# A change to a kernel

A Trainium2 kernel in raw Bass. Each change is traced through the code before it is run; then its result is given, and at the end why.

## The inputs

The reference program's inputs, by name, type and shape:

~~~text
L0_attn_x: float32 [4, 512, 1024]
L0_attn_Wq: float32 [4096, 1024]
L0_attn_Wk: float32 [1024, 1024]
L0_attn_Wv: float32 [1024, 1024]
L0_attn_Wo: float32 [1024, 4096]
L0_attn_q_norm_w: float32 [128]
L0_attn_k_norm_w: float32 [128]
L0_ffn_lora_A: float32 [8, 16, 1024]
L0_ffn_lora_B: float32 [8, 1024, 16]
L0_ffn_W: float32 [1024, 1024]
L0_ffn_bias: float32 [1024]
L0_ffn_lora_weights: float32 [8]
~~~

## The kernel

This version passes the check below. Parts that the changes do not touch are left out, as marked.

~~~python
from contextlib import ExitStack
import concourse.bass as bass
from concourse import mybir
ALU = mybir.AluOpType
ACT = mybir.ActivationFunctionType
F32 = mybir.dt.float32
F32R = mybir.dt.float32r
P = 128
BATCH, S, D = 4, 512, 1024
H, HKV, HD = 32, 8, 128
G = H // HKV
NT = S // P
NK = D // P
TILE = 1024
# ... lines 15 to 18 left out
KV, Q01, Q23 = 0, 1, 2
PROJ = [[(Q23, t) for t in range(4)],
        [(KV, 0), (KV, 1), (KV, 2)],
        [(KV, 3), (Q01, 0), (Q01, 1)],
        [(Q01, 2), (Q01, 3)]]
P_AT = [P * i * (i + 1) // 2 for i in range(NT)]
PT_AT = [sum(S - P * m for m in range(k)) for k in range(NT)]
SLOT2 = 2
SLOT3 = 3
# ... lines 28 to 33 stand in the diff
        self.n = b * HKV + g
# ... lines 35 to 41 stand in the diff
    def gate(self, c):
# ... lines 43 to 49 stand in the diff
            return ctx.enter_context(nc.sbuf_tensor(name, shape, dt))
        def ps(name):
            return ctx.enter_context(nc.psum_tensor(name, [P, 512], F32))
        def sem(name):
            return ctx.enter_context(nc.semaphore(name))
        weff = nc.dram_tensor("weff", [NK, P, TILE], F32).ap()
        gate_dram = nc.dram_tensor("gate_dram", [NK, P, S], F32).ap()
        xtok = sb("xtok", [P, NT, D])
        xn_hi, xn_lo = sb("xn_hi", [P, NK, S], F32R), sb("xn_lo", [P, NK, S], F32R)
        acc = sb("acc", [P, NK, S])
        stage_a, stage_b = sb("stage_a", [P, 2, TILE]), sb("stage_b", [P, 2, TILE])
        wa_hi, wa_lo = sb("wa_hi", [P, 2, 2 * TILE], F32R), sb("wa_lo", [P, 2, 2 * TILE], F32R)
        wb_hi, wb_lo = sb("wb_hi", [P, 2, TILE], F32R), sb("wb_lo", [P, 2, TILE], F32R)
# ... lines 63 to 66 left out
        prob = sb("prob", [P, PW])
        pT_hi, pT_lo = sb("pT_hi", [P, PW], F32R), sb("pT_lo", [P, PW], F32R)
        bias_sb = sb("bias_sb", [P, 2, S])
        o_hi, o_lo = sb("o_hi", [P, 2, 2, S], F32R), sb("o_lo", [P, 2, 2, S], F32R)
        g_buf, x_buf = sb("g_buf", [P, 2, S]), sb("x_buf", [P, 2, S])
# ... lines 72 to 78 stand in the diff
        var_x, rinv_x, tmp_x, lnv_x = (sb(n, [P, NT]) for n in ("var_x", "rinv_x", "tmp_x", "lnv_x"))
        negmax, rowsum, rs_inv = (sb(n, [P, NT]) for n in ("negmax", "rowsum", "rs_inv"))
        bn = sb("bn", [P, NT, 12])
        mv = sb("mv", [P, NT, 2])
        proj_ps = [ps("proj0"), ps("proj1")]
        sc_ps = [ps("sc0"), ps("sc1")]
        tr_ps = [ps("tr0"), ps("tr1"), ps("tr2")]
        ot_ps = ps("ot")
        const_in = sem("const_in")
# ... lines 88 to 96 stand in the diff
        a_done = sem("a_done")
        out_done = sem("out_done")
        gate_done = sem("gate_done")
        s_done = sem("s_done")
        tr_done = sem("tr_done")
        pv_done = sem("pv_done")
        weff_done = sem("weff_done")
        a_free = sem("a_free")
        wa_hi_done, wb_hi_done = sem("wa_hi_done"), sem("wb_hi_done")
        exp_done = sem("exp_done")
        tr_hi = sem("tr_hi")
        ot_hi = sem("ot_hi")
        v_hi_done = sem("v_hi_done")
        ln_done, r0_done = sem("ln_done"), sem("r0_done")
# ... lines 111 to 116 stand in the diff
        fin_step, fin_done = sem("fin_step"), sem("fin_done")
        scored = sem("scored")
        rs_ready = sem("rs_ready")
        prob_ready = sem("prob_ready")
        tr_free = sem("tr_free")
# ... lines 122 to 124 left out
        var_ready = sem("var_ready")
        newton = sem("newton")
# ... lines 127 to 133 stand in the diff
        ln_stat, ln_newton, ln_ready = sem("ln_stat"), sem("ln_newton"), sem("ln_ready")
# ... lines 135 to 141 stand in the diff
            gate_at.append(buf[:, 0:S])
            x_at.append(buf[:, S:2 * S])
        gate_at.append(x_buf[:, 1, :])
        x_at.append(g_buf[:, 0, :])
        def wait_alone(eng, semaphore, value):
            eng.wait_ge(semaphore, value)
            eng.nop().then_inc(passed, 1)
        block = ctx.enter_context(nc.Block())
        @block.sync
        def _(sp):
            sp.nop().then_inc(gate_out[0], 16)
# ... lines 153 to 167 stand in the diff
                    sp.dma_start(stage_a[:, half, :], wa[dram * 2 + half]).then_inc(a_in[half], 16)
            def load_b(src, slot, free):
                sp.wait_ge(wb_ready, free)
                sp.dma_start(stage_b[:, slot, :], src).then_inc(b_in[slot], 16)
            def store_gate(b8, c):
# ... lines 173 to 202 stand in the diff
                sp.dma_start(x_at[c], xT[bass.ds(b8 + c, 1)].rearrange("o p n -> (o p) n")
                             ).then_inc(fin_in[c], 16)
# ... lines 205 to 216 stand in the diff
                             ).then_inc(x_in, 16)
                load_b(weff[3], 1, b40 + 4)
                load_b(weff[4], 0, b40 + 5)
                load_a(pos, 3, 3)
                store_gate(b8, 0)
                load_b(weff[5], 1, b40 + 6)
                store_gate(b8, 1)
                load_b(wo[0], 0, b40 + 7)
                load_a(pos, 4, 4)
                store_gate(b8, 2)
# ... lines 227 to 232 left out
                with sp.Fori(0, 3) as pair:
                    for h in range(2):
                        g = sp.snap(pair * 2 + (1 + h))
                        p, f = Pos(sp, b, g), sp.snap(b * 40 + g * 4)
                        load_b(wo[g * 4 - 1], 1, f + 6)
                        load_a(p, 3, g * 3 + 3)
                        load_b(wo[g * 4], 0, f + 7)
                        load_a(p, 4, g * 3 + 4)
                        load_b(wo[g * 4 + 1], 1, f + 8)
# ... lines 242 to 248 stand in the diff
                load_a(p, 4, 1)
                load_b(weff[7], 1, b40 + 36)
                load_b(wo[28], 0, b40 + 37)
                load_b(wo[29], 1, b40 + 38)
                load_result(stored, b8, 0, (v_ready, p.at(1, 1)))
# ... lines 254 to 257 left out
                load_result(stored, b8, 2, (tr_done, p.tb(10) + 1))
                load_result(stored, b8, 3, (tr_done, p.tb(22) + 1))
                for c in range(4, NK):
                    load_result(stored, b8, c)
                for c in range(NK):
# ... lines 263 to 272 stand in the diff
            pe.nop().then_inc(gate_done, GATE_LEAD)
            pe.nop().then_inc(pv_done, 1)
            before = [None, None]
            turn = [0]
            def proj_bank(release):
                n = turn[0] % 2
                if before[n] is not None:
                    pe.wait_ge(*before[n])
                before[n] = release
                turn[0] += 1
                return proj_ps[n]
            def three(out, hi_l, lo_l, hi_r, lo_r, first, last):
                pe.matmul(out, hi_l, hi_r, start=first, stop=False)
                pe.matmul(out, hi_l, lo_r, start=False, stop=False)
                return pe.matmul(out, lo_l, hi_r, start=False, stop=last)
            def project(pos, tile, t):
                slot = tile_slot(pos, tile)
                bank = proj_bank((a_free, pos.at(12, 4 * tile + t + 1 + 1)))
                if t == 0:
                    pe.wait_ge(wa_ready, pos.at(6, 2 * tile + 2 + SLOT2))
                for k in range(NK):
                    cols = slice(t * P, t * P + P)
                    w = slice(k * 256, k * 256 + 256)
                    mm = three(bank[:, 0:256], xn_hi[:, k, cols], xn_lo[:, k, cols],
                               wa_hi[:, slot, w], wa_lo[:, slot, w], k == 0, k == NK - 1)
                mm.then_inc(a_done, 1)
            def gate(pos, c, slot, pieces):
                bank = proj_bank((gate_free, pos.gate(c + 1)))
                pe.wait_ge(wb_ready, pieces)
                for k in range(NK):
                    w = slice(k * P, k * P + P)
                    mm = three(bank[:], wb_hi[:, slot, w], wb_lo[:, slot, w],
                               xn_hi[:, k, :], xn_lo[:, k, :], k == 0, k == NK - 1)
                mm.then_inc(gate_done, 1)
            def out_proj(pos, j, pair, slot, chunks):
                for c in chunks:
                    bank = proj_bank((out_free, pos.out(j, c + 1 + SLOT2)))
                    for hh in range(2):
                        w = slice(hh * 512 + c * P, hh * 512 + c * P + P)
                        mm = three(bank[:], wb_hi[:, slot, w], wb_lo[:, slot, w],
                                   o_hi[:, pair, hh, :], o_lo[:, pair, hh, :], hh == 0, hh == 1)
                    mm.then_inc(out_done, 1)
# ... lines 315 to 321 left out
            def attend(k):
                w = slice(PT_AT[k], PT_AT[k] + S - P * k)
                mm = three(ot_ps[:, P * k:S], v_hi[:, k, :], v_lo[:, k, :],
                           pT_hi[:, w], pT_lo[:, w], k == 0, k == NT - 1)
                if k == NT - 1:
                    mm.then_inc(pv_done, 1)
            def attend_ready(pos, j, before_bank):
                pe.wait_ge(tr_free, pos.tb(before_bank) + (1 + SLOT3))
                pe.wait_ge(ot_free, pos.at(4, j + 1))
            def turn_bank(pos, c):
                pe.wait_ge(tr_free, pos.tb(c) + (2 if c < 0 else 1))
                return tr_ps[(c + 1) % 3]
            def turn_probs(pos, c, key_tiles):
                for n, k in enumerate(key_tiles):
                    bank = turn_bank(pos, c + n)
                    for i in range(k, NT):
                        a = P_AT[i] + k * P
                        mm = pe.transpose(bank[:, i * P:i * P + P], prob[:, a:a + P], ident_sb[:])
                    mm.then_inc(tr_done, 1)
            def turn_rows(pos, rows, col, c, tile):
                pe.wait_ge(rows_ready, pos.at(3, tile + 1))
                bank = turn_bank(pos, c)
                for t in range(NT):
                    mm = pe.transpose(bank[:, t * P:t * P + P], rows[:, t, col:col + P], ident_sb[:])
                mm.then_inc(tr_done, 1)
# ... lines 347 to 349 left out
            def turn_x(pos, c0, chunks):
                for c in chunks:
                    bank = turn_bank(pos, c0 + c)
                    for t in range(NT):
                        mm = pe.transpose(bank[:, t * P:t * P + P], xtok[:, t, c * P:c * P + P],
# ... lines 355 to 379 stand in the diff
                pos.parity = gp
                for j in range(G):
                    pe.wait_ge(tr_free, pos.tb(5 * j - 5 if j else -1 if first else -2) + (1 + SLOT3))
# ... lines 383 to 395 left out
                    if behind:
                        pe.wait_ge(tr_free, pos.tb(5 * j - 1) + (1 + SLOT3))
# ... lines 398 to 418 left out
                    if last and j == 3:
                        turn_x(pos, 15, (2, 3, 4))
                        pe.wait_ge(wb_ready, pieces + SLOT2)
# ... lines 422 to 429 left out
                    if not late_gate:
                        pe.wait_ge(wb_ready, pieces + SLOT2)
# ... lines 432 to 444 left out
                    if last and j == 2:
                        pe.wait_ge(ln_ready, pos.b * 4 + 8)
# ... lines 447 to 453 stand in the diff
                before[0], before[1] = (out_free, pos.out(2, -1 + SLOT2)), (out_free, pos.out(2, SLOT2))
                pe.wait_ge(tr_free, pos.tb(-3) + (1 + SLOT3))
# ... lines 456 to 461 stand in the diff
                gate(pos, 1, 1, pos.at(0, 2 + SLOT2, 40))
                body(pos, 0, True, False)
                with pe.Fori(0, 3) as pair:
                    for h in range(2):
                        p = Pos(pe, b, pair * 2 + (1 + h))
# ... lines 467 to 474 left out
                for k in range(NT):
                    if k == NT - 1:
                        pe.wait_ge(tr_free, p.tb(26) + (1 + SLOT3))
                    attend(k)
                out_proj(p, 3, 0, 1, (3,))
                for j in range(2):
                    pe.wait_ge(wb_ready, p.at(4, 11 + j + SLOT2, 8))
# ... lines 482 to 491 stand in the diff
                for half in range(2):
                    act.wait_ge(a_in[half], pos.at(48, 16 * (tile + 1)))
                    if half == 0 and used is not None:
                        act.wait_ge(*used)
                    act.activation(wa_hi[:, slot, half * TILE:(half + 1) * TILE], stage_a[:, half, :],
                                   ACT.Copy).then_inc(wa_hi_done, 1)
            def out_used(pos, j):
                return out_done, pos.out(j, 4 + OUT_LEAD)
            def gate_used(pos, c):
                return gate_done, pos.gate(c + 1 + GATE_LEAD)
            def split_b(slot, landed, used):
                act.wait_ge(b_in[slot], landed)
                act.wait_ge(*used)
                act.activation(wb_hi[:, slot, :], stage_b[:, slot, :], ACT.Copy).then_inc(wb_hi_done, 1)
            def copy_rows(pos, tile, t):
                act.wait_ge(a_done, pos.at(12, 4 * tile + t + 1))
# ... lines 508 to 514 left out
            def take_hi(pos, c, dst, src=None, scale=1.0):
                act.wait_ge(tr_done, pos.tb(c) + 1)
                bank = tr_ps[(c + 1) % 3][:]
                act.activation(dst, bank if src is None else bank[:, src], ACT.Copy, scale=scale
                               ).then_inc(tr_hi, 1)
            def exps(pos, j):
                for i in range(NT):
                    act.wait_ge(scored, pos.at(16, 4 * j + i + 1 + SLOT2))
# ... lines 523 to 525 left out
            def head_out(pos, j, pair, hh):
                act.wait_ge(pv_done, pos.at(4, j + 1 + 1))
                act.activation(o_hi[:, pair, hh, :], ot_ps[:], ACT.Copy).then_inc(ot_hi, 1)
            def gate_exp_of(pos, c):
                bank = turn[0] % 2
# ... lines 531 to 537 left out
                act.activation(x_buf[:, c % 2, :], proj_ps[bank][:], ACT.Identity,
                               bias=fb[:, c:c + 1]).then_inc(gate_free, 1)
# ... lines 540 to 542 left out
            turn = [0]
            act.wait_ge(ln_var, 1)
# ... lines 545 to 564 stand in the diff
                    if not (first and j == 0):
                        head_out(pos, j - 1, 0 if j in (1, 2) else 1, (j - 1) % 2)
# ... lines 567 to 622 left out
                    if last and j == 2:
                        for c in range(2):
                            take_hi(pos, 15 + c, xn_hi[:, c, :])
                    if first and j < 2:
                        gate_exp_of(pos, 3 + 2 * j)
                    if first and j == 1:
                        act.wait_ge(ln_var, pos.b + 2)
# ... lines 630 to 652 stand in the diff
                split_b(0, pos.at(0, 32, 320), gate_used(pos, 0))
                gate_exp_of(pos, 1)
                body(pos, 0, True, False)
                with act.Fori(0, 3) as pair:
                    for h in range(2):
                        turn[0] = 0
                        body(Pos(act, b, pair * 2 + (1 + h)), (1 + h) % 2, False, False)
                turn[0] = 0
                p = Pos(act, b, 7)
# ... lines 662 to 673 stand in the diff
                    w = slice(half * TILE, (half + 1) * TILE)
                    pool.wait_ge(wa_hi_done, pos.at(6, 2 * tile + half + 1))
                    pool.tensor_tensor(wa_lo[:, slot, w], stage_a[:, half, :], wa_hi[:, slot, w],
                                       ALU.subtract).then_inc(wa_ready, 1)
            def low_b(slot, made):
                pool.wait_ge(wb_hi_done, made)
                pool.tensor_tensor(wb_lo[:, slot, :], stage_b[:, slot, :], wb_hi[:, slot, :],
                                   ALU.subtract).then_inc(wb_ready, 1)
            def bias_of(pos, j):
# ... lines 683 to 696 stand in the diff
                        wait_alone(pool, bias_ready, pos.at(4, 4))
                        if last:
                            pool.tensor_copy(slope[:], slope0[:]).then_inc(slope_ready, 1)
                        else:
                            pool.tensor_scalar(slope[:], slope[:], 0.5, None, ALU.mult
# ... lines 702 to 712 left out
                    if last and j in (1, 2):
                        low_b(1, pos.at(4, [8, 10][j - 1], 8))
                    if j == 0:
                        low_a(pos, 3 + KV, gp)
                    if j == 1:
# ... lines 718 to 728 stand in the diff
                    for h in range(2):
                        body(Pos(pool, b, pair * 2 + (1 + h)), (1 + h) % 2, False, False)
                p = Pos(pool, b, 7)
                body(p, 1, False, True)
                low_b(1, p.at(4, 12, 8))
                for c in range(NK):
# ... lines 735 to 749 stand in the diff
                dve.tensor_tensor(tmp[:, 0:n], tmp[:, 0:n], var[:, 0:n], ALU.mult).then_inc(done, 1)
                dve.wait_ge(done, count(2))
                dve.tensor_scalar(tmp[:, 0:n], tmp[:, 0:n], -0.5, 1.5, ALU.mult, ALU.add
                                  ).then_inc(done, 1)
                dve.wait_ge(done, count(3))
# ... lines 755 to 763 stand in the diff
                    return
                ins.then_inc(ln_stat, 1)
                wait_alone(dve, ln_stat, r(2, 1))
                for t in range(NT):
                    ins = dve.bn_aggr(mv[:, t, :], bn[:, t, :])
                ins.then_inc(ln_stat, 1)
                dve.wait_ge(ln_stat, r(2, 2))
                dve.tensor_scalar(var_x[:], mv[:, :, 1], LN_EPS, None, ALU.add).then_inc(ln_var, 1)
            def scale_x(r, tiles):
                if 0 in tiles:
                    dve.wait_ge(ln_r0, r(1, 1))
                    newton_step(NT, lambda c: r(4, c), ln_newton, rinv_x, var_x, tmp_x)
                for t in tiles:
                    dve.tensor_scalar(xtok[:, t, :], xtok[:, t, :], mv[:, t, 0:1], rinv_x[:, t:t + 1],
                                      ALU.subtract, ALU.mult).then_inc(ln_ready, 1)
# ... lines 779 to 796 left out
            def scale_rows(pos, tile):
# ... lines 798 to 806 left out
                dve.tensor_tensor(r, r, f, ALU.mult).then_inc(rows_ready, 1)
            def take_lo(pos, c, dst, hi, src=None, scale=None):
                dve.wait_ge(tr_hi, pos.tb(c) + 1)
                bank = tr_ps[(c + 1) % 3][:]
                bank = bank if src is None else bank[:, src]
                if scale is None:
                    dve.tensor_tensor(dst, bank, hi, ALU.subtract).then_inc(tr_free, 1)
                else:
                    dve.scalar_tensor_tensor(out=dst, in0=bank, scalar=scale, in1=hi, op0=ALU.mult,
                                             op1=ALU.subtract).then_inc(tr_free, 1)
            def bias_and_max(pos, j, c=None):
                if c is not None:
                    gate_sum(pos, c)
                dve.wait_ge(bias_ready, pos.at(4, j + 1))
                for i in range(NT):
# ... lines 822 to 825 left out
                    dve.tensor_tensor_reduce(prob[:, P_AT[i]:P_AT[i] + w], sc_ps[i % 2][:, 0:w],
                                             bias_sb[:, j % 2, S - w:S], -1.0, 3e38,
                                             ALU.add, ALU.min, negmax[:, i:i + 1]).then_inc(scored, 1)
# ... lines 829 to 840 left out
            def add_out(pos, j, c, chunk, copy):
                bank = proj_ps[turn[0] % 2][:]
# ... lines 843 to 845 left out
                if copy:
                    dve.tensor_copy(a, bank).then_inc(out_free, 1)
                else:
                    dve.tensor_tensor(a, a, bank, ALU.add).then_inc(out_free, 1)
            def gate_sum(pos, c):
                e = g_buf[:, c % 2, :]
                dve.wait_ge(gate_exp, pos.gate(c + 1))
                dve.tensor_scalar(e, e, 1.0, None, ALU.add).then_inc(gate_step, 1)
# ... lines 854 to 860 left out
            def gate_product(pos, c):
                z = x_buf[:, c % 2, :]
                dve.wait_ge(gate_step, pos.at(0, 2 * c + 2, 16))
                dve.tensor_tensor(z, z, g_buf[:, c % 2, :], ALU.mult).then_inc(gate_ready, 1)
# ... lines 865 to 871 left out
            GATE_PARTS = [[None, (2, (0,)), (2, (1, 2)), (2, (3,))],
                          [None, None, None],
# ... lines 874 to 886 stand in the diff
                dve.wait_ge(lora_hi, i + 1)
# ... lines 888 to 899 stand in the diff
                    bias_and_max(pos, j, 7 if last and j == 3 else None)
                    if last and j == 3:
# ... lines 902 to 928 left out
                    for tile, t in groups:
                        row_stats(pos, tile, t)
                        turn[0] += 1
                        at = groups.index((tile, t))
# ... lines 933 to 939 stand in the diff
                            if (tile, t) != groups[-1]:
                                scale_rows(pos, tile)
# ... lines 942 to 947 left out
                    half = 4 * (j % 2)
# ... lines 949 to 983 left out
                    if last and j == 2:
                        for c in range(2):
                            take_lo(pos, 15 + c, xn_lo[:, c, :], xn_hi[:, c, :])
                    if adds:
# ... lines 988 to 994 stand in the diff
                    for t in range(NT):
                        row_stats(pos, tile, t)
# ... lines 997 to 1002 stand in the diff
                gate(pos, 0, (0, 1))
                body(pos, 0, True, False)
                with dve.Fori(0, 3) as pair:
# ... lines 1006 to 1013 left out
                for c in range(NK + 1):
                    if c < NK:
                        add_out(p, 4, c, c, False)
                    if c > 0:
                        done = c - 1
                        dve.wait_ge(out_free, p.out(4, done + 1 + SLOT2))
                        loads = 16 if done == NK - 1 else 32
# ... lines 1021 to 1026 stand in the diff
    from concourse.bass_utils import run_bass_kernel_spmd
    def f(name):
        return np.asarray(inputs[name])
    x = f("L0_attn_x")
    x_tok = x.reshape(BATCH, NT, P, D).transpose(0, 2, 1, 3)
# ... lines 1032 to 1035 left out
    wa = np.concatenate([wkv, wq], axis=4).transpose(3, 4, 0, 2, 1, 5).reshape(HKV * 6, P, TILE)
    wo = f("L0_attn_Wo").T.reshape(HKV, 2, 2, HD, 2, 512).transpose(0, 1, 4, 3, 2, 5)
    key = np.arange(S)[None, :] - np.arange(P)[:, None] - (S - P)
# ... lines 1039 to 1045 stand in the diff
        "wT": f("L0_ffn_W").T.reshape(NK, P, D),
        "lora_a": f("L0_ffn_lora_A").reshape(P, D),
        "lora_bt": f("L0_ffn_lora_B").transpose(0, 2, 1).reshape(P, D),
        "lw": f("L0_ffn_lora_weights").reshape(8, 1),
# ... lines 1050 to 1053 left out
        "slopes": np.tile(np.array([start * start ** i for i in range(G)], np.float32), (P, 1)),
# ... lines 1055 to 1063 left out
~~~

## The check

Each version is built for the chip and then run in the instruction-level simulator with its race detector on. The run must end, and the outputs must be finite and agree with the reference within bounds. A version can fail by a data race, a semaphore race, a deadlock, NaN or inf, wrong values, a read of memory that it has not written, or a refusal by the build. The simulator fills memory that was never written with NaN and refuses most reads of bytes that still belong to an earlier tile.

## Change 1, to the kernel above

~~~diff
--- before.py
+++ after.py
@@ -28,6 +28,8 @@
 OUT_LEAD = 8
 GATE_LEAD = 2
 FIN_LEAD = NK
+def held(eng, v):
+    return v if isinstance(v, int) else eng.snap(v)
 class Pos:
     def __init__(self, eng, b, g):
         self.eng, self.b, self.kept = eng, b, {}
@@ -35,7 +37,7 @@
     def at(self, k, c, kb=0):
         if (k, kb) not in self.kept:
             v = self.n * k + self.b * kb if kb else self.n * k
-            self.kept[k, kb] = self.eng.snap(v)
+            self.kept[k, kb] = held(self.eng, v)
         return self.kept[k, kb] + c
     def out(self, j, c):
         return self.at(16, 4 * j - 8 + c)
@@ -43,7 +45,7 @@
         return self.at(0, c, 8)
     def tb(self, c):
         return self.at(21, c + 10, 8)
-def build_layer(nc, x_tok, x_last, xT, wa, wo, wT, lora_a, lora_bt, lw, ffn_b, qw, kw, rel, slopes,
+def build_layer(nc, x_tok, x_first, xT, wa, wo, wT, lora_a, lora_bt, lw, ffn_b, qw, kw, rel, slopes,
                 ident, outT):
     with ExitStack() as ctx:
         def sb(name, shape, dt=F32):
@@ -72,7 +74,7 @@
         ident_sb, rel_sb = sb("ident_sb", [P, P]), sb("rel_sb", [P, S])
         slope0, slope = sb("slope0", [P, G]), sb("slope", [P, G])
         qw_sb, kw_sb, qkw = sb("qw_sb", [P, 1]), sb("kw_sb", [P, 1]), sb("qkw", [P, 1])
-        fb, nfb, lw_sb = sb("fb", [P, NK]), sb("nfb", [P, NK]), sb("lw_sb", [P, 1])
+        fb, lw_sb = sb("fb", [P, NK]), sb("lw_sb", [P, 1])
         sq = sb("sq", [P, 8, HD])
         ss, var, rinv, tmp = (sb(n, [P, 8]) for n in ("ss", "var", "rinv", "tmp"))
         lnv = sb("lnv", [P, 8])
@@ -88,9 +90,10 @@
         x_in = sem("x_in")
         a_in = [sem("a_in0"), sem("a_in1")]
         b_in = [sem("b_in0"), sem("b_in1")]
-        lora_in = sem("lora_in")
-        wt_in = [sem(f"wt_in{i}") for i in range(4)]
-        weff_out = [sem(f"weff_out{i}") for i in range(4)]
+        x0_in = [sem(f"x0_in{t}") for t in range(NT)]
+        lw_in = sem("lw_in")
+        wt_in = [sem(f"wt_in{k}") for k in range(NK)]
+        weff_out = sem("weff_out")
         gate_out = [sem("gate_out0"), sem("gate_out1")]
         fin_in = [sem(f"fin_in{c}") for c in range(NK)]
         res_out = [sem("res_out0"), sem("res_out1")]
@@ -111,6 +114,7 @@
         gate_free = sem("gate_free")
         gate_exp = sem("gate_exp")
         lora_hi = sem("lora_hi")
+        merged_hi = sem("merged_hi")
         wa_ready, wb_ready = sem("wa_ready"), sem("wb_ready")
         bias_ready = sem("bias_ready")
         slope_ready = sem("slope_ready")
@@ -127,7 +131,7 @@
         rows_ready = sem("rows_ready")
         out_free = sem("out_free")
         gate_step, gate_ready = sem("gate_step"), sem("gate_ready")
-        small_ready = sem("small_ready")
+        qkw_ready = sem("qkw_ready")
         lora_ready = sem("lora_ready")
         lora_scaled = sem("lora_scaled")
         weff_ready = sem("weff_ready")
@@ -135,7 +139,16 @@
         ln_var = sem("ln_var")
         ln_log, ln_r0 = sem("ln_log"), sem("ln_r0")
         passed = sem("passed")
-        CONSTS = 8 + 7
+        CONSTS = 6
+        def gate_rows(k):
+            if k < NT:
+                return acc[:, 2 * k:2 * k + 2, :].rearrange("p a n -> p (a n)")
+            return xtok[:, k - NT, :]
+        def gate_tile(c, part):
+            if part == 1:
+                return xtok[:, :, c * P:c * P + P]
+            rows = acc[:].rearrange("p (k a) n -> p k a n", a=2)
+            return rows[:, :, c // 4, c % 4 * P:c % 4 * P + P]
         gate_at, x_at = [], []
         for buf in [raw[t][:].rearrange("p t w -> p (t w)") for t in (KV, Q01, Q23)] + [
                 xtok[:, t, :] for t in range(NT)]:
@@ -153,15 +166,21 @@
             sp.nop().then_inc(gate_out[1], 16)
             sp.nop().then_inc(res_out[0], 16)
             sp.nop().then_inc(res_out[1], 16)
-            sp.dma_start(xtok[:], x_last).then_inc(x_in, 16)
-            for dst, src in ((ident_sb, ident), (rel_sb, rel), (slope0, slopes), (qw_sb, qw),
-                             (kw_sb, kw), (fb, ffn_b), (slope, slopes)):
+            sp.dma_start(xtok[:, 0, :], x_first[:, 0, :]).then_inc(x0_in[0], 16)
+            sp.dma_start(ident_sb[:], ident).then_inc(const_in, 16)
+            for t in range(1, NT):
+                sp.dma_start(xtok[:, t, :], x_first[:, t, :]).then_inc(x0_in[t], 16)
+            for half in range(2):
+                sp.dma_start(stage_a[:, half, :], wa[half]).then_inc(a_in[half], 16)
+            for dst, src in ((rel_sb, rel), (slope0, slopes), (slope, slopes), (qw_sb, qw),
+                             (kw_sb, kw)):
                 sp.dma_start(dst[:], src).then_inc(const_in, 16)
+            sp.dma_start(stage_b[:, 0, :], lora_a).then_inc(b_in[0], 16)
+            sp.dma_start(stage_b[:, 1, :], lora_bt).then_inc(b_in[1], 16)
+            sp.dma_start(fb[:], ffn_b).then_inc(lw_in, 16)
             for n in range(8):
                 sp.dma_start(lw_sb[16 * n:16 * n + 16, :],
-                             lw[n:n + 1, :].to_broadcast([16, 1])).then_inc(const_in, 16)
-            sp.dma_start(stage_b[:, 0, :], lora_a).then_inc(lora_in, 16)
-            sp.dma_start(stage_b[:, 1, :], lora_bt).then_inc(lora_in, 16)
+                             lw[n:n + 1, :].to_broadcast([16, 1])).then_inc(lw_in, 16)
             def load_a(pos, tile, dram):
                 for half in range(2):
                     sp.wait_ge(wa_ready, pos.at(6, 2 * tile + half + 1))
@@ -173,30 +192,18 @@
                 sp.wait_ge(gate_ready, b8 + (c + 1))
                 sp.dma_start(gate_dram[c], x_buf[:, c % 2, :]).then_inc(gate_out[c % 2], 16)
             for half in range(2):
-                sp.dma_start(stage_a[:, half, :], wa[half]).then_inc(a_in[half], 16)
+                sp.wait_ge(wa_ready, SLOT2 + half + 1)
+                sp.dma_start(stage_a[:, half, :], wa[2 + half]).then_inc(a_in[half], 16)
             for k in range(NK):
-                if k >= 4:
-                    sp.wait_ge(weff_out[k - 4], 16)
-                sp.dma_start(acc[:, 2 * (k % 4):2 * (k % 4) + 2, :].rearrange("p a n -> p (a n)"),
-                             wT[k]).then_inc(wt_in[k % 4], 16)
-                if k == 3:
-                    for half in range(2):
-                        sp.wait_ge(wa_ready, SLOT2 + half + 1)
-                        sp.dma_start(stage_a[:, half, :], wa[2 + half]).then_inc(a_in[half], 16)
-                if k >= 3:
-                    for m in ([0] if k == 3 else [k - 3]):
-                        sp.wait_ge(weff_ready, 2 * m + 2)
-                        sp.dma_start(weff.rearrange("c d (k o) -> d c k o", k=NK)[:, :, m, :],
-                                     acc[:, 2 * (m % 4):2 * (m % 4) + 2, :].rearrange(
-                                         "p a (c o) -> p (a c) o", o=P)).then_inc(weff_out[m % 4], 16)
-            for m in range(NK - 3, NK):
-                sp.wait_ge(weff_ready, 2 * m + 2)
-                sp.dma_start(weff.rearrange("c d (k o) -> d c k o", k=NK)[:, :, m, :],
-                             acc[:, 2 * (m % 4):2 * (m % 4) + 2, :].rearrange(
-                                 "p a (c o) -> p (a c) o", o=P)).then_inc(weff_out[m % 4], 16)
-            sp.wait_ge(lora_ready, 4)
-            for i in range(4):
-                sp.wait_ge(weff_out[i], 32)
+                if k == NT:
+                    sp.wait_ge(tr_done, NK)
+                sp.dma_start(gate_rows(k), wT[k]).then_inc(wt_in[k], 16)
+            for k in range(NK):
+                sp.wait_ge(weff_ready, 2 * k + 2)
+                sp.dma_start(weff.rearrange("c d (k o) -> d c k o", k=NK)[:, :, k, :],
+                             gate_rows(k).rearrange("p (c o) -> p c o", o=P)
+                             ).then_inc(weff_out, 16)
+            sp.wait_ge(weff_out, 16 * NK)
             def load_result(stored, b8, c, after=None):
                 if after is not None:
                     sp.wait_ge(*after)
@@ -205,12 +212,14 @@
                 if c < NK - 1:
                     sp.wait_ge(gate_out[c % 2], stored[c % 2] + (16 * (c // 2) + 32))
                     sp.dma_start(gate_at[c], gate_dram[c]).then_inc(fin_in[c], 16)
-            with sp.Fori(0, BATCH) as b:
+            def batch(b, opening):
                 pos = Pos(sp, b, 0)
-                b8, b40 = sp.snap(b * 8), sp.snap(b * 40)
-                load_b(weff[0], 0, b40 + 1)
+                b8, b40 = held(sp, b * 8), held(sp, b * 40)
+                if not opening:
+                    load_b(weff[0], 0, b40 + 1)
                 load_a(pos, Q23, 2)
-                load_b(weff[1], 1, b40 + 2)
+                if not opening:
+                    load_b(weff[1], 1, b40 + 2)
                 load_b(weff[2], 0, b40 + 3)
                 sp.wait_ge(tr_done, pos.tb(-2))
                 sp.dma_start(xtok[:], x_tok[bass.ds(b, 1)].rearrange("o p t d -> (o p) t d")
@@ -242,7 +251,7 @@
                         load_b(wo[g * 4 + 2], 0, f + 9)
                         load_a(p, 5, g * 3 + 5)
                 p = Pos(sp, b, 7)
-                stored = [sp.snap(b * 64), sp.snap(b * 48)]
+                stored = [held(sp, b * 64), held(sp, b * 48)]
                 load_b(weff[6], 1, b40 + 34)
                 load_a(p, 3, 0)
                 load_b(wo[27], 0, b40 + 35)
@@ -263,10 +272,13 @@
                     sp.wait_ge(fin_done, b8 + (c + 1 + FIN_LEAD))
                     sp.dma_start(outT[bass.ds(b8 + c, 1)].rearrange("o p n -> (o p) n"),
                                  acc[:, c, :]).then_inc(res_out[c % 2], 16)
+            batch(0, True)
+            with sp.Fori(1, BATCH) as b:
+                batch(b, False)
             for i in range(2):
                 sp.wait_ge(res_out[i], 64 * BATCH + 16)
                 sp.wait_ge(gate_out[i], [64, 48][i] * BATCH + 16)
-            sp.wait_ge(x_in, 16 * (BATCH + 1))
+            sp.wait_ge(x_in, 16 * BATCH)
         @block.tensor
         def _(pe):
             pe.nop().then_inc(out_done, OUT_LEAD)
@@ -355,25 +367,26 @@
                                           ident_sb[:])
                     mm.then_inc(tr_done, 1)
             pe.wait_ge(const_in, 16 * CONSTS)
-            pe.wait_ge(ln_ready, 4)
-            for c in range(NK):
+            for c in range(2 * NT):
+                t, half = divmod(c, 2)
+                pe.wait_ge(ln_ready, t + 1)
                 pe.wait_ge(tr_free, c + 1)
-                for t in range(NT):
-                    mm = pe.transpose(tr_ps[c % 3][:, t * P:t * P + P], xtok[:, t, c * P:c * P + P],
+                for i in range(4):
+                    k = 4 * half + i
+                    mm = pe.transpose(tr_ps[c % 3][:, i * P:i * P + P], xtok[:, t, k * P:k * P + P],
                                       ident_sb[:])
                 mm.then_inc(tr_done, 1)
-            pe.wait_ge(lora_ready, 4)
-            for n in range(2 * NK):
-                if n >= 2:
-                    pe.wait_ge(weff_ready, n - 1)
-                k, half = divmod(n, 2)
-                a, o = slice(k * P, k * P + P), slice(half * 512, half * 512 + 512)
-                three(proj_ps[n % 2][:], o_hi[:, 0].rearrange("p h s -> p (h s)")[:, a],
-                      o_lo[:, 0].rearrange("p h s -> p (h s)")[:, a],
-                      o_hi[:, 1].rearrange("p h s -> p (h s)")[:, o],
-                      o_lo[:, 1].rearrange("p h s -> p (h s)")[:, o], True, True
-                      ).then_inc(weff_done, 1)
-            pe.wait_ge(weff_ready, 2 * NK)
+            def merge_gate():
+                pe.wait_ge(lora_ready, 4)
+                for n in range(2 * NK):
+                    bank = proj_bank((weff_ready, n + 1))
+                    k, half = divmod(n, 2)
+                    a, o = slice(k * P, k * P + P), slice(half * 512, half * 512 + 512)
+                    three(bank[:], o_hi[:, 0].rearrange("p h s -> p (h s)")[:, a],
+                          o_lo[:, 0].rearrange("p h s -> p (h s)")[:, a],
+                          o_hi[:, 1].rearrange("p h s -> p (h s)")[:, o],
+                          o_lo[:, 1].rearrange("p h s -> p (h s)")[:, o], True, True
+                          ).then_inc(weff_done, 1)
             def tile_slot(pos, tile):
                 return (pos.parity + tile) % 2
             def body(pos, gp, first, last):
@@ -447,7 +460,7 @@
                         turn_x(pos, 15, (0, 1))
                     if not late_gate:
                         out_proj(pos, j, pair, slot, (3,))
-            with pe.Fori(0, BATCH) as b:
+            def batch(b, opening):
                 turn[0] = 0
                 pos = Pos(pe, b, 0)
                 pos.parity = 0
@@ -456,6 +469,8 @@
                 for tile in (KV, Q01):
                     for t in range(NT):
                         project(pos, tile, t)
+                if opening:
+                    merge_gate()
                 gate(pos, 0, 0, pos.at(0, 1 + SLOT2, 40))
                 turn_rows(pos, raw[KV], 0, -2, KV)
                 turn_queries(pos, 0, -1)
@@ -482,10 +497,12 @@
                     if j == 0:
                         pe.wait_ge(ot_free, p.at(4, 4 + 1))
                     out_proj(p, 4 + j, 1, j, range(4))
+            batch(0, True)
+            with pe.Fori(1, BATCH) as b:
+                batch(b, False)
         @block.scalar
         def _(act):
             act.nop().then_inc(a_free, 1)
-            act.wait_ge(const_in, 16 * CONSTS)
             act.preload_act_table_set("natural_log_exp_and_others")
             def split_a(pos, tile, parity, used):
                 slot = (parity + tile) % 2
@@ -545,20 +562,32 @@
             act.activation(lnv_x[:], var_x[:], ACT.Ln).then_inc(ln_log, 1)
             act.wait_ge(ln_log, 1)
             act.activation(rinv_x[:], lnv_x[:], ACT.Exp, scale=-0.5).then_inc(ln_r0, 1)
-            for tile in (KV, Q01):
-                for half in range(2):
-                    act.wait_ge(a_in[half], 16 * (tile + 1))
-                    act.activation(wa_hi[:, tile, half * TILE:(half + 1) * TILE],
-                                   stage_a[:, half, :], ACT.Copy).then_inc(wa_hi_done, 1)
-            for c in range(NK):
+            def first_a(tile, half):
+                act.wait_ge(a_in[half], 16 * (tile + 1))
+                act.activation(wa_hi[:, tile, half * TILE:(half + 1) * TILE],
+                               stage_a[:, half, :], ACT.Copy).then_inc(wa_hi_done, 1)
+            for c in range(2 * NT):
+                if c in (0, 2):
+                    first_a(KV, c // 2)
+                t, half = divmod(c, 2)
                 act.wait_ge(tr_done, c + 1)
-                act.activation(xn_hi[:, c, :], tr_ps[c % 3][:], ACT.Copy).then_inc(tr_hi, 1)
-            act.wait_ge(lora_in, 32)
+                act.activation(xn_hi[:, 4 * half:4 * half + 4, t * P:t * P + P],
+                               tr_ps[c % 3][:].rearrange("p (k o) -> p k o", o=P), ACT.Copy
+                               ).then_inc(tr_hi, 1)
+            act.wait_ge(b_in[0], 16)
             act.activation(o_hi[:, 0].rearrange("p h s -> p (h s)"), stage_b[:, 0, :], ACT.Copy
                            ).then_inc(lora_hi, 1)
             act.wait_ge(lora_scaled, 1)
             act.activation(o_hi[:, 1].rearrange("p h s -> p (h s)"), stage_b[:, 1, :], ACT.Copy
                            ).then_inc(lora_hi, 1)
+            first_a(Q01, 0)
+            def split_merged():
+                for part in range(2):
+                    act.wait_ge(weff_ready, 8 * part + 7)
+                    for c in range(2):
+                        act.activation(wb_hi[:, c, part * 512:part * 512 + 512].rearrange(
+                            "p (k o) -> p k o", o=P), gate_tile(c, part), ACT.Copy
+                            ).then_inc([merged_hi, wb_hi_done][part], 1)
             def body(pos, gp, first, last):
                 for j in range(G):
                     exps(pos, j)
@@ -630,23 +659,30 @@
                         act.activation(lnv_x[:], var_x[:], ACT.Ln).then_inc(ln_log, 1)
                         act.wait_ge(ln_log, pos.b + 2)
                         act.activation(rinv_x[:], lnv_x[:], ACT.Exp, scale=-0.5).then_inc(ln_r0, 1)
-            act.wait_ge(small_ready, 2)
-            with act.Fori(0, BATCH) as b:
+            act.wait_ge(qkw_ready, 1)
+            act.wait_ge(lw_in, 16 * 9)
+            def batch(b, opening):
                 turn[0] = 0
                 pos = Pos(act, b, 0)
                 act.wait_ge(fin_done, pos.gate(1))
                 for t in range(NT):
                     copy_rows(pos, KV, t)
                     turn[0] += 1
+                    if opening and t == 1:
+                        first_a(Q01, 1)
                 rsqrt(pos, KV, 4)
-                split_b(0, pos.at(0, 16, 320), out_used(pos, 0))
+                if not opening:
+                    split_b(0, pos.at(0, 16, 320), out_used(pos, 0))
                 split_a(pos, Q23, 0, (a_done, pos.at(12, 4)))
                 act.wait_ge(fin_done, pos.gate(2))
                 for t in range(NT):
                     copy_rows(pos, Q01, t)
                     turn[0] += 1
                 rsqrt(pos, Q01, 8)
-                split_b(1, pos.at(0, 16, 320), out_used(pos, 1))
+                if opening:
+                    split_merged()
+                else:
+                    split_b(1, pos.at(0, 16, 320), out_used(pos, 1))
                 gate_exp_of(pos, 0)
                 take_hi(pos, -2, kT_hi[:], scale=qkw[:, 0:1])
                 take_hi(pos, -1, qT_hi[:, 0, :])
@@ -662,12 +698,14 @@
                 body(p, 1, False, True)
                 head_out(p, 3, 1, 1)
                 split_b(1, p.at(32, 96, 64), out_used(p, 3))
+            batch(0, True)
+            with act.Fori(1, BATCH) as b:
+                batch(b, False)
         @block.gpsimd
         def _(pool):
             pool.nop().then_inc(wa_ready, SLOT2)
             pool.nop().then_inc(wb_ready, SLOT2)
             pool.nop().then_inc(fin_done, FIN_LEAD)
-            pool.wait_ge(const_in, 16 * CONSTS)
             def low_a(pos, tile, parity):
                 slot = (parity + tile) % 2
                 for half in range(2):
@@ -683,14 +721,26 @@
                 wait_alone(pool, scored, pos.at(16, 4 * j - 4 + SLOT2))
                 pool.tensor_scalar(bias_sb[:, j % 2, :], rel_sb[:], slope[:, j % 4:j % 4 + 1], None,
                                    ALU.mult).then_inc(bias_ready, 1)
-            pool.tensor_scalar(bias_sb[:, 0, :], rel_sb[:], slope[:, 0:1], None, ALU.mult
-                               ).then_inc(bias_ready, 1)
             for tile in (KV, Q01):
                 for half in range(2):
                     w = slice(half * TILE, (half + 1) * TILE)
                     pool.wait_ge(wa_hi_done, 2 * tile + half + 1)
                     pool.tensor_tensor(wa_lo[:, tile, w], stage_a[:, half, :], wa_hi[:, tile, w],
                                        ALU.subtract).then_inc(wa_ready, 1)
+                if tile == KV:
+                    pool.wait_ge(const_in, 16 * CONSTS)
+                    pool.tensor_scalar(bias_sb[:, 0, :], rel_sb[:], slope[:, 0:1], None, ALU.mult
+                                       ).then_inc(bias_ready, 1)
+            def low_merged():
+                for part in range(2):
+                    for c in range(2):
+                        pool.wait_ge([merged_hi, wb_hi_done][part], c + 1)
+                        w = slice(part * 512, part * 512 + 512)
+                        low = pool.tensor_tensor(
+                            wb_lo[:, c, w].rearrange("p (k o) -> p k o", o=P), gate_tile(c, part),
+                            wb_hi[:, c, w].rearrange("p (k o) -> p k o", o=P), ALU.subtract)
+                        if part == 1:
+                            low.then_inc(wb_ready, 1)
             def body(pos, gp, first, last):
                 for j in range(G):
                     if j == 3:
@@ -718,11 +768,15 @@
                         low_a(pos, 3 + Q01, gp)
                     if j == 3 and not last:
                         low_a(pos, 3 + Q23, gp)
-            with pool.Fori(0, BATCH) as b:
+            def batch(b, opening):
                 pos = Pos(pool, b, 0)
-                low_b(0, pos.at(0, 1, 40))
+                if not opening:
+                    low_b(0, pos.at(0, 1, 40))
                 low_a(pos, Q23, 0)
-                low_b(1, pos.at(0, 2, 40))
+                if opening:
+                    low_merged()
+                else:
+                    low_b(1, pos.at(0, 2, 40))
                 low_b(0, pos.at(0, 3, 40))
                 body(pos, 0, True, False)
                 with pool.Fori(0, 3) as pair:
@@ -735,15 +789,15 @@
                     pool.wait_ge(fin_step, b * 8 + (c + 1))
                     pool.tensor_tensor(acc[:, c, :], x_at[c], acc[:, c, :], ALU.add
                                        ).then_inc(fin_done, 1)
+            batch(0, True)
+            with pool.Fori(1, BATCH) as b:
+                batch(b, False)
         @block.vector
         def _(dve):
             dve.nop().then_inc(scored, SLOT2)
             dve.nop().then_inc(tr_free, SLOT3)
             dve.nop().then_inc(out_free, SLOT2)
             dve.nop().then_inc(ot_free, 1)
-            dve.wait_ge(const_in, 16 * CONSTS)
-            dve.tensor_tensor(qkw[:], qw_sb[:], kw_sb[:], ALU.mult).then_inc(small_ready, 1)
-            dve.tensor_scalar(nfb[:], fb[:], -1.0, None, ALU.mult).then_inc(small_ready, 1)
             def newton_step(n, count, done, rinv, var, tmp):
                 dve.tensor_tensor(tmp[:, 0:n], rinv[:, 0:n], rinv[:, 0:n], ALU.mult).then_inc(done, 1)
                 dve.wait_ge(done, count(1))
@@ -755,9 +809,11 @@
                 dve.tensor_tensor(rinv[:, 0:n], rinv[:, 0:n], tmp[:, 0:n], ALU.mult).then_inc(done, 1)
                 dve.wait_ge(done, count(4))
             def layer_norm_stats(loaded, r, tiles):
-                if 0 in tiles:
+                if loaded is not None and 0 in tiles:
                     dve.wait_ge(x_in, loaded)
                 for t in tiles:
+                    if loaded is None:
+                        dve.wait_ge(x0_in[t], 16)
                     for i in range(2):
                         ins = dve.bn_stats(bn[:, t, 6 * i:6 * i + 6], xtok[:, t, 512 * i:512 * i + 512])
                 if NT - 1 not in tiles:
@@ -874,13 +930,25 @@
                           [None, (4, (2,)), (4, (3,))],
                           [(5, (2,)), (5, (3,))]]
             STAT_TILES = {(1, 0): (0, 1), (1, 1): (2,), (1, 2): (3,)}
-            layer_norm_stats(16, lambda k, c: c, range(NT))
-            scale_x(lambda k, c: c, range(NT))
-            for c in range(NK):
-                dve.wait_ge(tr_hi, c + 1)
-                dve.tensor_tensor(xn_lo[:, c, :], tr_ps[c % 3][:], xn_hi[:, c, :], ALU.subtract
-                                  ).then_inc(tr_free, 1)
-            dve.wait_ge(lora_in, 32)
+            def first_lo(t):
+                for half in range(2):
+                    c = 2 * t + half
+                    dve.wait_ge(tr_hi, c + 1)
+                    x = slice(4 * half, 4 * half + 4)
+                    dve.tensor_tensor(xn_lo[:, x, t * P:t * P + P],
+                                      tr_ps[c % 3][:].rearrange("p (k o) -> p k o", o=P),
+                                      xn_hi[:, x, t * P:t * P + P], ALU.subtract
+                                      ).then_inc(tr_free, 1)
+            layer_norm_stats(None, lambda k, c: c, range(NT))
+            for t in range(NT):
+                scale_x(lambda k, c: c, (t,))
+                if t > 0:
+                    first_lo(t - 1)
+            first_lo(NT - 1)
+            dve.wait_ge(const_in, 16 * CONSTS)
+            dve.tensor_tensor(qkw[:], qw_sb[:], kw_sb[:], ALU.mult).then_inc(qkw_ready, 1)
+            dve.wait_ge(b_in[1], 16)
+            dve.wait_ge(lw_in, 16 * 9)
             dve.tensor_scalar(stage_b[:, 1, :], stage_b[:, 1, :], lw_sb[:, 0:1], LORA_SCALE,
                               ALU.mult, ALU.mult).then_inc(lora_scaled, 1)
             for i in range(2):
@@ -888,12 +956,15 @@
                 dve.tensor_tensor(o_lo[:, i].rearrange("p h s -> p (h s)"), stage_b[:, i, :],
                                   o_hi[:, i].rearrange("p h s -> p (h s)"), ALU.subtract
                                   ).then_inc(lora_ready, 2)
-            for n in range(2 * NK):
-                k, half = divmod(n, 2)
-                dve.wait_ge(wt_in[k % 4], 16 * (k // 4 + 1))
-                dve.wait_ge(weff_done, n + 1)
-                w = acc[:, 2 * (k % 4) + half, :]
-                dve.tensor_tensor(w, w, proj_ps[n % 2][:], ALU.add).then_inc(weff_ready, 1)
+            def merge_gate():
+                for n in range(2 * NK):
+                    k, half = divmod(n, 2)
+                    dve.wait_ge(wt_in[k], 16)
+                    dve.wait_ge(weff_done, n + 1)
+                    w = gate_rows(k)[:, half * 512:half * 512 + 512]
+                    dve.tensor_tensor(w, w, proj_ps[turn[0] % 2][:], ALU.add
+                                      ).then_inc(weff_ready, 1)
+                    turn[0] += 1
             turn = [0]
             def body(pos, gp, first, last):
                 for j in range(G):
@@ -933,7 +1004,7 @@
                         if first and GATE_PARTS[j][at]:
                             gate(pos, *GATE_PARTS[j][at])
                         if first and (j, at) in STAT_TILES:
-                            layer_norm_stats(pos.b * 16 + 32, lambda k, c: pos.b * k + (k + c),
+                            layer_norm_stats(pos.b * 16 + 16, lambda k, c: pos.b * k + (k + c),
                                              STAT_TILES[j, at])
                         if t == 3:
                             row_var(pos, tile)
@@ -988,7 +1059,7 @@
                         add_out(pos, j, 3, half + 3, first)
                     else:
                         turn[0] += 1
-            with dve.Fori(0, BATCH) as b:
+            def batch(b, opening):
                 turn[0] = 0
                 pos = Pos(dve, b, 0)
                 for tile in (KV, Q01):
@@ -997,6 +1068,8 @@
                         turn[0] += 1
                     row_var(pos, tile)
                     scale_rows(pos, tile)
+                if opening:
+                    merge_gate()
                 turn[0] += 2
                 take_lo(pos, -2, kT_lo[:], kT_hi[:], scale=qkw[:, 0:1])
                 take_lo(pos, -1, qT_lo[:, 0, :], qT_hi[:, 0, :])
@@ -1021,6 +1094,9 @@
                         dve.wait_ge(fin_in[done], b * loads + loads)
                         a = acc[:, done, :]
                         dve.tensor_tensor(a, a, gate_at[done], ALU.mult).then_inc(fin_step, 1)
+            batch(0, True)
+            with dve.Fori(1, BATCH) as b:
+                batch(b, False)
 def kernel(**inputs):
     import numpy as np
     import concourse.bacc as bacc
@@ -1039,7 +1115,7 @@
     start = 2.0 ** (-2.0 ** (-2.0))
     arrays = {
         "x_tok": np.roll(x_tok, -1, axis=0),
-        "x_last": x_tok[0],
+        "x_first": x_tok[0],
         "xT": x.transpose(0, 2, 1).reshape(BATCH * NK, P, S),
         "wa": wa,
         "wo": wo.reshape(HKV * 4, P, TILE),
~~~

### Trace

1. The diff in order.
- `held` returns ints unsnapped. `Pos.at` and several counters use it.
- Parameter `x_last` becomes `x_first`, and `nfb` is dropped.
- Semaphores: `x0_in[t]`, `lw_in`, `wt_in[8]`, one `weff_out`, `merged_hi` and `qkw_ready` replace the old ones. `CONSTS` goes from 15 to 6.
- `gate_rows` and `gate_tile` put W_eff rows 0-3 in `acc` and rows 4-7 in `xtok`.
- SP: new load order, LoRA through `b_in`, W_eff stores, batch 0 peeled, and the `weff[0]` and `weff[1]` loads skipped in it.
- PE: per-row-tile transposes, with the merge moved behind the KV and Q01 projections.
- ACT: `first_a` interleaved, `split_merged` added.
- Pool: const wait moved, `low_merged` added.
- DVE: `first_lo`, merge moved, `x_in` counts lowered by 16.
- Host: array renamed.

2. Is `held` sound with b = 0? `self.n = b * HKV + g` is the int 0 or 7 outside the pair loop, so `at` stays int. With a register g, `held` snaps it. `bass.ds(b8 + c, 1)` then takes ints. `Fori(1, BATCH)` covers batches 1-3, so no batch is lost. The printed uses close.

3. Constants. `const_in` receives ident, rel, slope0, slope, qw and kw: six, so 96 matches `16 * CONSTS`. `lw_in` receives fb and eight lw pieces: nine, matching `16 * 9`. ACT waits for `lw_in` before its batches, so `fb` is covered. Pool waits for `const_in` before reading `rel_sb` and `slope`. Each wait is for the full total, so the Trainium skill's DMA page, which warns about DMAs sharing one semaphore when the wait is for a partial count, raises no objection.

4. `nfb` is gone and no printed line uses it, but most of the body of `gate_exp_of` is left out. That point cannot be settled from the printed lines.

5. Opening transposes. PE group c = 0 waits for `ln_ready` 1 and `tr_free` 1 (the lead is 3). c = 3 needs `tr_free` 4, which is `first_lo(0)` half 0. DVE reaches it after `scale_x` of tiles 0 and 1. That half needs `tr_hi` 1, and ACT gives it after `first_a(KV, 0)`, whose DMA was issued without a wait. c = 7 needs `tr_free` 8, the fifth DVE subtraction (c = 4, tile 2), which runs after `scale_x` of tile 3. That needs `tr_hi` 5, already reachable. Totals are 8 for `tr_done` and 8+3 for `tr_free`, the same as before. No cycle.

6. Weight tiles. SP waits for `wa_ready` 3 and 4, which are Pool's KV halves. They need ACT's `first_a(KV, 0)` and `first_a(KV, 1)` at c = 0 and c = 2. `first_a(Q01, 0)` follows the LoRA copies. `first_a(Q01, 1)` comes after two `copy_rows` of KV, which need `a_done` 2 and hence only `wa_ready` 4. PE's Q01 projection waits for 6 and gets it. ACT's order KV0, KV1, Q01-0, Q01-1 matches Pool's `wa_hi_done` counts 1-4. Closed.

7. Merge banks. PE has turn 8 after eight projections, so n = 0 takes bank 0 behind `a_free` 8, and n = 1 takes bank 1 behind 9. From n = 2 the release is `(weff_ready, n-1)`, the earlier add on that bank. At n = 15 it waits for 14. DVE also has turn 8, so `proj_ps[turn[0] % 2]` matches. Both reach turn 24, and the following gate takes bank 0 behind `weff_ready` 15. Closed.

8. Values in `split_merged`. Columns 0-255 of rows 0-3 are adds n = 0, 2, 4, 6, so `weff_ready` 7 covers part 0. Rows 4-7 are n = 8, 10, 12, 14, so 15 covers part 1. Layout `k * P + o` in `wb_hi` matches the `weff` store. Correct.

9. `b_in` counts. LoRA gives 16 on each slot in place of `weff[0]` and `weff[1]`. `weff[2]` brings slot 0 to 32, which `split_b(0, pos.at(0, 32, 320), ...)` expects. Can `weff[2]` overwrite `lora_a` in `stage_b` slot 0 too soon? It waits for `wb_ready` 3, which follows Pool, ACT, the merge and `lora_ready`. Closed.

10. W_eff rows written into `xtok`. Loads for k = 4-7 wait for `tr_done` 8, so the opening transposes are over. The stores read `xtok` and are all waited for by `sp.wait_ge(weff_out, 16 * NK)`. `acc` is untouched until later adds.

11. Who else reads `xtok` before batch 0 reloads it? ACT and Pool do, through `gate_tile(c, 1)`, which returns `xtok[:, :, c * P:c * P + P]`. Pool's sequence is part 0 c = 0, part 0 c = 1, part 1 c = 0, part 1 c = 1. Only part 1 has `low.then_inc(wb_ready, 1)`. With the lead of 2, c = 0 brings `wb_ready` to 3 and c = 1 brings it to 4.

12. SP in batch 0 runs `load_a(pos, Q23, 2)`, waiting for `wa_ready` 5 and 6, then `load_b(weff[2], 0, b40 + 3)`, waiting for `wb_ready` 3. Then come `sp.wait_ge(tr_done, pos.tb(-2))` and the DMA `xtok[:] <- x_tok[...]`. `pos.tb(-2)` is 8 at b = 0, already met by the opening transposes. `load_b(weff[3], 1, b40 + 4)`, whose wait would cover c = 1, stands after the `xtok` DMA.

13. Does anything else order the c = 1 reads before that DMA? `wb_ready` 3 proves Pool's work only up to its part 1 c = 0 subtraction, which itself waited for `wb_hi_done` 1. ACT's part 1 c = 1 copy raises `wb_hi_done` to 2, which only Pool's c = 1 step waits for. The `weff_out` wait proves the DVE adds and stores, not these copies. So `xtok[:, :, 128:256]` is read by Pool, and by ACT, with no semaphore path to the DMA that rewrites all of `xtok`. In time, Pool's c = 1 read starts right after `wb_ready` reaches 3, just as SP issues `weff[2]` and then the `xtok` load. The Trainium skill's overview page calls unsynced concurrent access to the same memory a real hazard, since each engine runs its own stream. The suspicion stands.

14. Remaining places. `x_in` now counts b*16+16, and the final wait is 16 * BATCH for four loads, which is consistent. PE `gate(pos, 0, ...)` waits for `wb_ready` 3, behind both slot 0 parts. `gate(pos, 1, ...)` waits for 4. Pool's `low_b(0, 3)` follows the two merged `wb_hi_done` increments. No deadlock was found.

15. Weighing. The missing order between the batch 0 `xtok` reload and the part 1 c = 1 reads follows from printed counts and holds on every schedule. It comes before any output. If the overlap went unnoticed, wrong gate weights would be the next form. The unseen use of `nfb` is only possible. The forecast is a data race on `xtok`.

Verdict before the run: it fails with a data race (chance of passing: 7 in 100).

### Result

The version deadlocked.

~~~text
DeadlockException: Deadlock detected!
simulate(): machine quiescent with 60 timeline(s) still parked — deadlock:
  core 0 I-10140: parked on SemWait { wait: SyncWait { sync_type: semaphore, id: 140, ant_name: Some("wa_hi_done"), wait_mode: sem_ge_imm, wait_value: Some(5), wait_reg: None }, receive_overhead_ns: 35 }
  core 0 I-10889: parked on SemWait { wait: SyncWait { sync_type: semaphore, id: 139, ant_name: Some("a_free"), wait_mode: sem_ge_imm, wait_value: Some(6), wait_reg: None }, receive_overhead_ns: 7 }
[cut]
~~~

## Trying a fix

The message shows `wa_hi_done` short of 5, Pool's wait in `low_a(pos, Q23, 0)`, and `a_free` short of 6, DVE's wait in `row_stats(pos, Q01, 0)`; PE's bank wait before Q01 projection t = 2 wants the same count. Both need ACT, which stands at `split_a(pos, Q23, ...)` for `a_in` 48. SP issues that load only after its W_eff stores, which wait for `weff_ready`. Moving DVE's `merge_gate` behind the Q01 rows closed the cycle: DVE needs ACT's Q01 copies, which follow `split_a`. SP must issue the Q23 load before the stores; this keeps the merge where the change put it. Steps 6 and 7 missed SP's order. Steps 11 to 13 also hold: the `xtok` reload needs `wb_ready` 4, not 3, before it in the opening batch.

~~~diff
--- before.py
+++ after.py
@@ -199,4 +199,5 @@
                     sp.wait_ge(tr_done, NK)
                 sp.dma_start(gate_rows(k), wT[k]).then_inc(wt_in[k], 16)
+            load_a(Pos(sp, 0, 0), Q23, 2)
             for k in range(NK):
                 sp.wait_ge(weff_ready, 2 * k + 2)
@@ -218,8 +219,9 @@
                 if not opening:
                     load_b(weff[0], 0, b40 + 1)
-                load_a(pos, Q23, 2)
-                if not opening:
+                    load_a(pos, Q23, 2)
                     load_b(weff[1], 1, b40 + 2)
                 load_b(weff[2], 0, b40 + 3)
+                if opening:
+                    sp.wait_ge(wb_ready, b40 + 4)
                 sp.wait_ge(tr_done, pos.tb(-2))
                 sp.dma_start(xtok[:], x_tok[bass.ds(b, 1)].rearrange("o p t d -> (o p) t d")
~~~

The early load waits for `wa_ready` 5 and 6, the Q01 halves, which need only KV projections, two KV copies and loads already issued. ACT then gets `a_in` 48, so the Q01 copies and the merge can proceed. `wb_ready` 4 follows Pool's last merged subtraction, hence both engines' `xtok` reads, and needs nothing that SP issues later. Load counts stay the same. The remaining risk is a hidden race or a left-out reader around the moved merge. Chance of passing: 80 in 100.

The patched version passed the check.

The pass confirms that the early load breaks the cycle, which cures the deadlock; the `wb_ready` 4 wait was not run alone, and the patched version was not run on a chip. The stores lose no overlap: `weff_ready` needs Q01 projections, which already wait for `wa_ready` 6. The reload gives up only the unsafe overlap. The forecast's "need only" is false: `first_a(Q01, 0)` also stands behind `lora_scaled` from DVE.

## Why change 1 failed

A `wait_ge` blocks its in-order queue until its count arrives, so work behind it cannot supply that count, nor anything that the count needs. Before the change, the merge ran ahead of the batch loop, free of the Q01 copies, so SP's stores could end before `load_a(pos, Q23, 2)`. After it, PE's half of the merge needs those copies too, through its own bank wait for `a_free` 6. That `copy_rows` raises `a_free`, and that DVE's `row_stats` waits for the copies, rests on left-out lines; the places where ACT and SP stand are read from the code, since the message is cut. A chip would hang too: the Trainium skill's page on debugging hangs names unsatisfiable semaphore waits as a cause.

The trace in hindsight. Step 6 holds for the counts it names but stopped short. It followed ACT through KV and Q01 and closed without the third tile, although `split_a(pos, Q23, 0, (a_done, pos.at(12, 4)))` stands between the KV and Q01 copies. Step 7 then assumed that PE reaches turn 8, where PE stops at turn 6. Step 12 quoted `load_a(pos, Q23, 2)` and checked only its `wa_ready` waits, not that it stands behind the `weff_out` wait. Step 14's "No deadlock was found" rested on these. Counting `a_in[0]`, 32 before the stores against the 48 that ACT wants, would have shown the cycle.

Step 15 was false in forecasting that the run meets a data race on `xtok`: in that run SP never issues the reload. The missing order of steps 11 to 13 stands in the text of the failing version, masked by the deadlock. The patched version has that order, since `sp.wait_ge(wb_ready, b40 + 4)` now stands before the `xtok` load in the opening batch.

To carry over. When work moves later in its queue, as the merge did here, list for each queue what now stands ahead of that work, and check that nothing needed there is issued only after a wait for the work's results.
